# A change to a kernel

A Trainium2 kernel in Tile. Each change is traced through the code before it is run; then its result is given, and at the end why.

## The inputs

From the reference program:

~~~python
kernel_name = 'mk_seq_preln_d1_jaxref_r4_86b858'
def setup_inputs(seed: int=0):
    np.random.seed(seed)
    _w = jnp.asarray
    def _L0_attn_setup():
        import math
        import jax, jax.numpy as jnp
        import numpy as np
        N_EMBD = 256
        N_HEAD = 16
        HEAD_DIM = N_EMBD // N_HEAD
        def alibi_slopes(n_heads):
            start = 2.0 ** (-2.0 ** (-(math.log2(n_heads) - 3)))
            return np.array([start * start ** i for i in range(n_heads)], dtype=np.float32)
        key = jax.random.key(seed)
        k1, k2, k3 = jax.random.split(key, 3)
        B, T, C = (2, 512, N_EMBD)
        x = jax.random.normal(k1, (B, T, C), dtype=jnp.float32)
        w_attn = jax.random.normal(k2, (3 * C, C), dtype=jnp.float32) * (1.0 / math.sqrt(C))
        w_proj = jax.random.normal(k3, (C, C), dtype=jnp.float32) * (1.0 / math.sqrt(C))
        return {'x': x, 'w_attn': w_attn, 'w_proj': w_proj}
    _L0_attn_in = _L0_attn_setup()
    def _L0_ffn_setup():
        import jax, jax.numpy as jnp
        import numpy as np
        H = 16
        E = 8
        EPS = 1e-05
        def _layernorm(x, g, b):
            mu = jnp.mean(x, axis=-1, keepdims=True)
            var = jnp.mean(jnp.square(x - mu), axis=-1, keepdims=True)
            return (x - mu) * jax.lax.rsqrt(var + EPS) * g + b
        key = jax.random.key(seed)
        T, B, C = (256, 8, 256)
        ks = jax.random.split(key, 12)
        s = 0.02
        return {'x': jax.random.normal(ks[0], (T, B, C), jnp.float32), 'in_proj_w': jax.random.normal(ks[1], (3 * C, C), jnp.float32) * s, 'in_proj_b': jnp.zeros((3 * C,), jnp.float32), 'out_w': jax.random.normal(ks[2], (C, C), jnp.float32) * s, 'out_b': jnp.zeros((C,), jnp.float32), 'ln1_g': jnp.ones((C,), jnp.float32), 'ln1_b': jnp.zeros((C,), jnp.float32), 'router_w': jax.random.normal(ks[3], (E, C), jnp.float32) * s, 'router_b': jnp.zeros((E,), jnp.float32), 'w1': jax.random.normal(ks[4], (E, C, C), jnp.float32) * s, 'b1': jnp.zeros((E, C), jnp.float32), 'w2': jax.random.normal(ks[5], (E, C, C), jnp.float32) * s, 'b2': jnp.zeros((E, C), jnp.float32), 'ln2_g': jnp.ones((C,), jnp.float32), 'ln2_b': jnp.zeros((C,), jnp.float32)}
    _L0_ffn_in = _L0_ffn_setup()
    _d = {'L0_attn_x': _L0_attn_in['x'], 'L0_attn_w_attn': _L0_attn_in['w_attn'], 'L0_attn_w_proj': _L0_attn_in['w_proj'], 'L0_ffn_in_proj_w': _L0_ffn_in['in_proj_w'], 'L0_ffn_in_proj_b': _L0_ffn_in['in_proj_b'], 'L0_ffn_out_w': _L0_ffn_in['out_w'], 'L0_ffn_out_b': _L0_ffn_in['out_b'], 'L0_ffn_ln1_g': _L0_ffn_in['ln1_g'], 'L0_ffn_ln1_b': _L0_ffn_in['ln1_b'], 'L0_ffn_router_w': _L0_ffn_in['router_w'], 'L0_ffn_router_b': _L0_ffn_in['router_b'], 'L0_ffn_w1': _L0_ffn_in['w1'], 'L0_ffn_b1': _L0_ffn_in['b1'], 'L0_ffn_w2': _L0_ffn_in['w2'], 'L0_ffn_b2': _L0_ffn_in['b2'], 'L0_ffn_ln2_g': _L0_ffn_in['ln2_g'], 'L0_ffn_ln2_b': _L0_ffn_in['ln2_b']}
    _x0 = _d['L0_attn_x']
    _d['L0_attn_x'] = jax.random.normal(jax.random.fold_in(jax.random.key(seed), 1), (4, 1024, 256), dtype=_x0.dtype)
    del _x0
    return _d
~~~

## The kernel

This version passes the check below. Parts that the changes do not touch are left out, as marked.

~~~python
import math
from contextlib import ExitStack
import concourse.bass as bass
import concourse.tile as tile
from concourse import mybir
from concourse._compat import with_exitstack
F32 = mybir.dt.float32
BF16 = mybir.dt.bfloat16
I32 = mybir.dt.int32
AF = mybir.ActivationFunctionType
ALU = mybir.AluOpType
AX = mybir.AxisListType
PSUM = bass.MemoryType.PSUM
P = 128
B, T, C = 4, 1024, 256
H, D, E = 16, 16, 8
S = 32
G = H // 4
NT = T // P
CC = C // P
QC = 512
EPS = 1e-5
W = 256
PC = W // P
NC = T // W
VD = D + 1
VS = (H - 1) * VD + S + 1
PARTS = ((0, 1, 2, 3, 4, 5), (6, 7))
NOWHERE = 1 << 20
STEEP = -400.0
MASKED = -1e30
LEAST, MOST = 1e-15, 1e15
X_BUFS = 10
N_PROBS = 7
TURNED = 2
EARLY = 5
KQ_BUFS = 2
D_SLOT, E_SLOT = 5.6, 2.5
EXP_ZERO = -126 * math.log(2.0)
IDENT, MASK_Q, MASK_K, K_ROWS, SLOPES, Q_ROW, IOTA, EARLIER = (
    0, P, 2 * P, 3 * P, 3 * P + T, 3 * P + T + G, 3 * P + T + G + 1, 3 * P + T + G + 1 + E,
)
N_CONST = EARLIER + E * E
B_IN, B_OUT, G1, B1, G2, B2, RB = 0, 3 * C, 4 * C, 5 * C, 6 * C, 7 * C, 8 * C
N_ROWS = 8 * C + E
@with_exitstack
def general_layer(ctx: ExitStack, tc: tile.TileContext, x, wq, wk, wv, wp, w_in, w_out, w_r,
               w1, b1, w2, b2, rows, consts, pick, out):
    nc = tc.nc
    pool = lambda name, bufs, **k: tc.tile_pool(name=name, bufs=bufs, **k)
    keep = ctx.enter_context(pool("keep", 1))
    small = ctx.enter_context(pool("small", 4))
    con = keep.tile([P, N_CONST], F32, tag="con", name="con")
    xs = [keep.tile([P, NT, C], F32, tag=f"x{b}", name=f"x{b}") for b in range(B)]
# ... lines 55 to 61 left out
    def load(name, src, shape, engine=nc.sync, into=keep):
        t = into.tile(shape, F32, tag=name, name=name)
        engine.dma_start(t, src)
        return t
# ... lines 66 to 79 left out
    bf = keep.tile([P, 3 * P], BF16, tag="bf", name="bf")
# ... lines 81 to 83 left out
    pick_bf = keep.tile([E, E * P], BF16, tag="pick_bf", name="pick_bf")
    nc.vector.tensor_copy(pick_bf, pick_sb)
    eps = keep.tile([P, 1], F32, tag="eps", name="eps")
    nc.gpsimd.memset(eps, EPS)
    def row(at, n=C):
        return row_sb[:, at:at + n]
    def normalised(dst, src, n, name):
        stats = small.tile([P, NT, 6], F32, tag="stats", name=f"stats_{name}")
        mv = small.tile([P, NT, 2], F32, tag="mv", name=f"mv_{name}")
        rstd = small.tile([P, NT], F32, tag="rstd", name=f"rstd_{name}")
# ... lines 94 to 102 left out
    def flipped(dst, src, psum, tag, name, copy):
        for cc in range(CC):
            pt = psum.tile([P, QC], F32, tag=tag, name=f"{name}_{cc}")
            for i in range(4):
                nc.tensor.transpose(
                    pt[:, i * P:(i + 1) * P], src[:, i, cc * P:(cc + 1) * P], ident
                )
            copy(dst[:, cc], pt)
    with first as part:
# ... lines 112 to 114 left out
        ps_s = part.enter_context(pool("ps_s", 3, space=PSUM))
        ps_v = part.enter_context(pool("ps_v", 1, space=PSUM))
        ps_m = part.enter_context(pool("ps_m", 1, space=PSUM))
        values, lowest = [], []
        for n in range(2):
            v = pad.tile([P, NT, H, S], F32, tag=f"v{n}", name=f"v{n}")
# ... lines 121 to 123 left out
            m = pad.tile([P, NT, P], F32, tag=f"low{n}", name=f"low{n}")
# ... lines 125 to 127 left out
        def prepare(b):
            xt = act.tile([P, CC, T], F32, tag="xt", name=f"xt_{b}")
            turned[b] = xt
            for hf in range(2):
                xn = act.tile([P, half, C], F32, tag="xn", name=f"xn_{b}_{hf}")
# ... lines 133 to 141 left out
            for i in range(NT):
                pm = ps_m.tile([P, QC], F32, tag="m", name=f"vp_{b}_{i}")
# ... lines 144 to 154 left out
        def largest(b, g):
            name = f"{b}_{g}"
            xt = turned[b]
            qt = heads.tile([P, T], F32, tag="q", name=f"q_{name}")
            kt = heads.tile([P, T], F32, tag="k", name=f"k_{name}")
            for hf in range(T // QC):
                at = slice(hf * QC, (hf + 1) * QC)
                for w, t in ((wq_sb, qt), (wk_sb, kt)):
                    pm = ps_m.tile([P, QC], F32, tag="m", name=f"qkp_{name}")
# ... lines 164 to 179 left out
            part_low = small.tile([P, 2, NT, 4], F32, tag="part_low", name=f"low_{name}")
            nc.gpsimd.memset(part_low[:, 1, :half], 3e38)
            for i in range(NT):
                for c in range(i // half + 1):
                    own = c == i // half
                    width = (i % half + 1) * P if own else QC
                    for pair in range(2):
                        ps = ps_s.tile([P, 2, QC], F32, tag="s", name=f"sq_{name}")
# ... lines 188 to 208 left out
            for hf in range(2):
                pm = ps_m.tile([P, QC], F32, tag="m", name=f"mp_{name}")
# ... lines 211 to 218 left out
        def attend(b, g, ys):
# ... lines 220 to 222 left out
            for c in range(T // QC):
                n_k = half * (c + 1)
                pv = ps_v.tile([P, QC], F32, tag="v", name=f"pv_{name}")
                def weigh(kb, off, pair, pt):
                    for j in range(2):
                        h = 2 * pair + j
                        nc.tensor.matmul(
                            pv[h * S:(h + 1) * S, off:], vt[:, kb, 4 * g + h], pt[:, j, off:],
                            start=kb == 0, stop=kb == n_k - 1,
                        )
                waiting = []
                for kb in range(n_k):
                    own = kb >= half * c
                    off = (kb - half * c) * P if own else 0
                    for pair in range(2):
                        ps = ps_s.tile([P, 2, QC], F32, tag="s", name=f"sk_{name}")
# ... lines 239 to 248 left out
                        pt = probs.tile([P, 2, QC], F32, tag="p", name=f"p_{name}")
# ... lines 250 to 256 left out
                yt = act.tile([P, QC], F32, tag="yt", name=f"yt_{name}")
                nc.scalar.copy(yt, pv)
                pm = ps_m.tile([P, 4, 4, S], F32, tag="m", name=f"yp_{name}")
# ... lines 260 to 263 left out
                share = small.tile([P, 4, 4], F32, tag="share", name=f"share_{name}")
# ... lines 265 to 274 left out
        def project(b, ys):
            for c in range(T // QC):
                yc = act.tile([P, CC, QC], F32, tag="yc", name=f"yc_{b}_{c}", bufs=1)
                flipped(yc, ys[c], ps_m, "m", f"ycp_{b}_{c}", nc.vector.tensor_copy)
                for i in range(half):
                    pm = ps_m.tile([P, QC], F32, tag="m", name=f"op_{b}_{c}")
# ... lines 281 to 287 left out
        def ahead(b, g):
            if b < B:
                if g == 0:
                    yield from prepare(b)
                yield from largest(b, g)
        def steps(gen, n):
            for _ in range(n):
                if next(gen, gen) is gen:
                    return
        steps(ahead(0, 0), 1000)
        for b in range(B):
            ys = [
                act.tile([P, half, C], F32, tag="ys", name=f"ys_{b}_{c}", bufs=3)
# ... lines 301 to 308 left out
    with ExitStack() as part:
# ... lines 310 to 315 left out
        w1_sb = wts.tile([P, E, CC, C], F32, tag="w1", name="w1")
        w2_sb = wts.tile([P, E, CC, C], F32, tag="w2", name="w2")
# ... lines 318 to 321 left out
        def wide(a):
            return a.unsqueeze(1).to_broadcast([P, B] + list(a.shape)[1:])
        state = [dict() for _ in range(NT)]
        def front(i):
            st = state[i]
            u = act.tile([P, B, C], F32, tag="u", name=f"u_{i}", bufs=1)
            normalised(lambda t: u[:, t], lambda t: xs[t][:, i], B, f"u_{i}")
            ut = act.tile([P, CC, QC], F32, tag="ut", name=f"ut_{i}")
            flipped(ut, u, ps_t, "t", f"utp_{i}", nc.scalar.copy)
            nc.gpsimd.tensor_tensor(u, u, wide(row(B_OUT)), ALU.add)
            qkv = act.tile([P, B, 3 * C], F32, tag="qkv", name=f"qkv_{i}", bufs=1)
            for t in range(B):
                pq = ps_q.tile([P, 2 * QC], F32, tag="q", name=f"qkvp_{i}_{t}")
# ... lines 335 to 342 left out
            sc = act.tile([P, B, B, H], F32, tag="sc", name=f"sc_{i}")
            for t in range(B):
                pr = act.tile([P, B, C], F32, tag="pr", name=f"pr_{i}_{t}")
# ... lines 346 to 350 left out
            top = small.tile([P, B, H], F32, tag="top", name=f"top_{i}")
# ... lines 352 to 355 left out
            tot = small.tile([P, B, H], F32, tag="tot", name=f"tot_{i}")
# ... lines 357 to 359 left out
            ctx_ = act.tile([P, B, C], F32, tag="ctx", name=f"ctx_{i}", bufs=1)
            for t in range(B):
                pr = act.tile([P, B, C], F32, tag="pr", name=f"pv_{i}_{t}")
# ... lines 363 to 372 left out
            ct = act.tile([P, CC, QC], F32, tag="ut", name=f"ct_{i}")
            flipped(ct, ctx_, ps_t, "t", f"ctp_{i}", nc.scalar.copy)
            for t in range(B):
                pm = ps_t.tile([P, QC], F32, tag="t", name=f"ao_{i}_{t}")
# ... lines 377 to 382 left out
            h = act.tile([P, B, C], F32, tag="h", name=f"h_{i}")
# ... lines 384 to 387 left out
            ht = act.tile([P, CC, QC], F32, tag="ht", name=f"ht_{i}")
            flipped(ht, h, ps_t, "t", f"htp_{i}", nc.scalar.copy)
            pm = ps_t.tile([P, QC], F32, tag="t", name=f"rp_{i}")
# ... lines 391 to 396 left out
            key = small.tile([P, B, E], F32, tag="key", name=f"key_{i}")
            best = small.tile([P, B], F32, tag="best", name=f"best_{i}")
# ... lines 399 to 405 left out
            before = act.tile([P, B, E, E], F32, tag="before", name=f"before_{i}", bufs=1)
            equal = act.tile([P, B, E, E], F32, tag="equal", name=f"equal_{i}", bufs=1)
# ... lines 408 to 416 left out
            rank = small.tile([P, B, E], F32, tag="rank", name=f"rank_{i}")
# ... lines 418 to 422 left out
            hot = small.tile([P, B, E], BF16, tag="hot", name=f"hot_{i}")
            nc.vector.tensor_tensor(hot, iota, each_e(best), ALU.is_equal)
            pm = ps_t.tile([P, QC], F32, tag="t", name=f"hp_{i}")
# ... lines 426 to 429 left out
            hot_t = act.tile([E, QC], F32, tag="hot_t", name=f"hot_t_{i}")
            hot_bf = act.tile([E, QC], BF16, tag="hot_bf", name=f"hot_bf_{i}")
# ... lines 432 to 435 left out
        def experts(i):
# ... lines 437 to 439 left out
            for e in range(E):
                pb = ps_t.tile([P, QC], F32, tag="t", name=f"pick_{i}_{e}")
# ... lines 442 to 444 left out
                he = act.tile([P, CC, QC], F32, tag="he", name=f"he_{i}_{e}", bufs=E)
                for fc in range(CC):
                    ph = ps_h.tile([P, QC], F32, tag="h", name=f"hid_{i}_{e}_{fc}")
# ... lines 448 to 452 left out
                    ge = act.tile([P, QC], F32, tag="ge", name=f"ge_{i}_{e}_{fc}", bufs=3)
# ... lines 454 to 459 left out
            for t in range(B):
                po = ps_o.tile([P, QC], F32, tag="o", name=f"moe_{i}_{t}")
# ... lines 462 to 472 left out
            o = act.tile([P, B, C], F32, tag="o", name=f"o_{i}", bufs=1)
# ... lines 474 to 492 left out
def fast_layer(ctx: ExitStack, tc: tile.TileContext, odd, x, wq, wk, wv, wp, w_in, w_out, w_r,
               w1, b1, w2, b2, rows, consts, pick, out):
    nc = tc.nc
    pool = lambda name, bufs, **k: tc.tile_pool(name=name, bufs=bufs, **k)
# ... lines 497 to 500 left out
    fact = ctx.enter_context(pool("fact", 1))
# ... lines 502 to 508 left out
    ps_s = attention.enter_context(pool("ps_s", 2, space=PSUM))
    ps_v = attention.enter_context(pool("ps_v", 1, space=PSUM))
    def const(name, shape, dtype=F32, into=keep):
        return into.tile(shape, dtype, tag=name, name=name)
    def load(name, src, shape, engine=nc.sync, into=keep):
        t = const(name, shape, into=into)
        engine.dma_start(t, src)
        return t
    def bank(name):
        return ps_m.tile([P, QC], F32, tag="m", name=name)
    batches = [(c, b) for c in range(NC) for b in range(B)]
    xs = {}
    def load_x(n):
        c, b = batches[n]
        t = xpool.tile([P, PC, C], F32, tag="x", name=f"x_{c}_{b}")
        nc.sync.dma_start(
            t, x[b].rearrange("(n p) c -> p n c", p=P)[:, PC * c:PC * (c + 1)]
        )
        xs[c, b] = t
# ... lines 528 to 531 left out
    slotted = fact.tile([P, 2, CC, G * P], F32, tag="qkv", name="slotted")
# ... lines 533 to 542 left out
    mask = fact.tile([P, P], F32, tag="sc", name="mask")
# ... lines 544 to 551 left out
    for k, at in enumerate((G1, B1, B_OUT)):
        nc.sync.dma_start(columns[:, k], rows[at:at + C].rearrange("(c p) -> p c", p=P))
    row_sb = load("rows", rows[G1:].partition_broadcast(P), [P, N_ROWS - G1])
    def row(at, n=C):
        return row_sb[:, at - G1:at - G1 + n]
    def wide(a):
        return a.unsqueeze(1).to_broadcast([P, B] + list(a.shape)[1:])
# ... lines 559 to 563 left out
    pos = fact.tile([P, T], F32, tag="pr", name="pos", bufs=2)
# ... lines 565 to 570 left out
    values = [const(f"v{n}", [P, NT, VS], into=pad) for n in range(2)]
# ... lines 572 to 590 left out
    slots = [const(f"slots{g}", [P, T + W], into=pad) for g in range(G)]
    def key_rows(g, lo, hi, engine):
        engine.tensor_scalar(
            slots[g][:, lo:hi], pos[:, lo:hi], k_by[:, g:g + 1], is_one, ALU.mult, ALU.add
        )
        if g == 0:
            for i in range(lo // P, hi // P):
                late = slots[g][:, i * P + P // 2:(i + 1) * P]
                engine.tensor_scalar(late, late, at_block[:, i:i + 1], None, ALU.add)
    def query_rows(c, g):
        qt = slots[g][:, T:]
        nc.vector.tensor_scalar(qt, q_pos, float(c * W), other, ALU.add, ALU.mult)
        nc.vector.tensor_scalar(qt, qt, at_row, q_by[:, g:g + 1], ALU.add, ALU.mult)
        if g == 0:
            for n in range(PC):
                early = qt[:, n * P:n * P + P // 2]
                i = PC * c + n
                nc.vector.tensor_scalar(early, early, steep[:, i:i + 1], None, ALU.add)
    def norm_stats(src, n, name, tag=""):
        stats = small.tile([P, B, 6], F32, tag="stats" + tag, name=f"stats_{name}")
        mv = small.tile([P, B, 2], F32, tag="mv" + tag, name=f"mv_{name}")
        rstd = small.tile([P, B], F32, tag="rstd" + tag, name=f"rstd_{name}")
        for i in range(n):
            nc.vector.bn_stats(stats[:, i], src(i))
            nc.vector.bn_aggr(mv[:, i], stats[:, i])
        nc.vector.tensor_scalar(rstd[:, :n], mv[:, :n, 1], EPS, None, ALU.add)
        return mv, rstd
    def norm_root(rstd, n):
        nc.gpsimd.tensor_tensor(
            rstd[:, :n], rstd[:, :n], minus_half.to_broadcast([P, n]), ALU.pow
        )
    def norm_apply(dst, src, n, mv, rstd, name, scalar=False):
        if scalar:
            shift = small.tile([P, B], F32, tag="shift", name=f"shift_{name}")
# ... lines 625 to 636 left out
    k_of = [dram.tile([C, T - W], F32, tag=f"k_{b}", name=f"k_{b}") for b in range(B)]
    v_of = [dram.tile([P, NT - PC, VS], F32, tag=f"v_{b}", name=f"v_{b}") for b in range(B)]
    y_of = [dram.tile([G, P, W], F32, tag=f"y_{n}", name=f"y_{n}") for n in range(len(batches))]
    r_of = [dram.tile([H, W], F32, tag=f"r_{n}", name=f"r_{n}") for n in range(len(batches))]
    sums = const("sums", [P, len(batches), H * W // P])
    wqk = const("wqk", [P, 2, CC, C], into=pad)
    held = {}
    def x_norm(n, stage):
        c, b = batches[n]
        src = lambda i: xs[c, b][:, i]
        if stage == 0:
            held["norm", n] = norm_stats(src, PC, f"x_{n}", "_x")
        elif stage == 1:
            norm_root(held["norm", n][1], PC)
        else:
            xn = act.tile([P, PC, C], F32, tag="xn", name=f"xn_{n}")
            norm_apply(lambda i: xn[:, i], src, PC, *held.pop(("norm", n)), f"x_{n}")
            held["xn", n] = xn
    def turn(n):
        xn = held.pop(("xn", n))
        xt = act.tile([P, CC, W], F32, tag="xt", name=f"xt_{n}", bufs=2)
        pm = bank(f"xtp_{n}")
        for cc in range(CC):
            for i in range(PC):
                nc.tensor.transpose(
                    pm[:, cc * W + i * P:cc * W + (i + 1) * P],
                    xn[:, i, cc * P:(cc + 1) * P], ident,
                )
        nc.scalar.copy(xt.rearrange("p c w -> p (c w)"), pm)
        held["xt", n] = xt
    def project_qk(n, half):
# ... lines 668 to 676 left out
        kq = act.tile([P, 2, W], F32, tag=f"kq{half}", name=f"kq_{n}_{half}", bufs=KQ_BUFS)
# ... lines 678 to 698 left out
    def load_values(n):
        c, b = batches[n]
        if c:
            nc.sync.dma_start(values[b % 2][:, :PC * c], v_of[b][:, :PC * c])
# ... lines 703 to 716 left out
    def score(n, g, r):
# ... lines 718 to 720 left out
        own = r == c
        width = W + P if own else 2 * W
        ps = [ps_s.tile([P, 2, QC], F32, tag="s", name=f"sk_{name}_{k}") for k in range(2)]
        for k in range(2):
            kb = 2 * r + k
            off = P if own and k else 0
            for h in range(4):
                rows_ = slice(h * S, (h + 1) * S)
# ... lines 729 to 733 left out
        for pair in range(2):
            pt = probs.tile([P, 2, QC], F32, tag="p", name=f"p_{name}_{pair}")
# ... lines 736 to 739 left out
        if own:
            for pt in pts:
# ... lines 742 to 745 left out
                )
        return pts
    def weigh(n, g, r, pts):
        c, b = batches[n]
        vt = values[b % 2]
        own = r == c
        if r == 0 and g % 2 == 0:
            held["pv"] = ps_v.tile([P, 2, W], F32, tag="v", name=f"pv_{n}_{g}")
        pv = held["pv"][:, g % 2]
        for k in range(2):
            off = P if own and k else 0
            for h in range(4):
                at = (4 * g + h) * VD
                nc.tensor.matmul(
                    pv[h * S:(h + 1) * S, off:W], vt[:, 2 * r + k, at:at + S],
                    pts[h // 2][:, h % 2, k * W:(k + 1) * W - off],
                    start=r == 0 and k == 0, stop=own and k == 1,
                )
        if own and g % 2:
            yt = ends.tile([P, 2, W], F32, tag="yt", name=f"yt_{n}_{g}", bufs=2)
            nc.scalar.copy(yt, held["pv"])
            nc.sync.dma_start(y_of[n][g - 1:g + 1].rearrange("g p w -> p g w"), yt)
    def heads_of(n):
        return y_of[n].rearrange("g p w -> (g p) w").rearrange("(h s) w -> h s w", s=S)
    def load_sums(n):
        part_of_row = W * H // P
        nc.sync.dma_start(
            sums[:, n], heads_of(n)[:, D].rearrange("h (k w) -> h k w", w=part_of_row)
        )
    def invert(n):
        inverse = small.tile([P, H * W // P], F32, tag="inverse", name=f"inverse_{n}", bufs=2)
        nc.vector.reciprocal(inverse, sums[:, n])
        nc.sync.dma_start(
            r_of[n].rearrange("h (k w) -> (h k) w", w=H * W // P), inverse
        )
    def load_y(n, direct=False):
        yc = ends.tile([P, CC, W], F32, tag="yc", name=f"yc_{n}", bufs=2)
        su = ends.tile([P, CC, W], F32, tag="su", name=f"su_{n}", bufs=2)
        some = P // D
        for cc in range(CC):
            at = slice(some * cc, some * (cc + 1))
            per_head = heads_of(n)[at, D:D + 1] if direct else r_of[n][at].unsqueeze(1)
            nc.sync.dma_start(su[:, cc], per_head.to_broadcast([some, D, W]))
            nc.sync.dma_start(yc[:, cc], heads_of(n)[at, :D])
        held["y", n] = yc, su
    def divide(n, direct=False):
        yc, su = held["y", n]
        if direct:
            nc.vector.reciprocal(su, su)
        nc.vector.tensor_tensor(yc, yc, su, ALU.mult)
    def project(n):
        yc, _ = held.pop(("y", n))
        pm = bank(f"op_{n}")
        for i in range(PC):
            for cc in range(CC):
                nc.tensor.matmul(
                    pm[:, i * C:(i + 1) * C], yc[:, cc, i * P:(i + 1) * P], wp_sb[:, cc],
                    start=cc == 0, stop=cc == CC - 1,
                )
        at = xs[batches[n]].rearrange("p n c -> p (n c)")
        nc.vector.tensor_tensor(at, at, pm, ALU.add)
    def numbered(name, shape, pattern, up=0, base=0, dtype=F32, into=keep):
        n = const(name + "_i", shape, I32, into)
        nc.gpsimd.iota(n, pattern=pattern, base=base, channel_multiplier=up)
        if dtype is I32:
            return n
        t = const(name, shape, dtype, into)
        nc.vector.tensor_copy(t, n)
        return t
    lower = const("lower", [P, P], BF16)
    ones_bf = const("ones_bf", [P, P], BF16)
    one_e = const("one_e", [P, E])
    b_bf = [const(f"b{k}_bf", [P, C], BF16) for k in (1, 2)]
    in_bf = const("in_bf", [P, 3 * C + E], BF16)
    out_bf = const("out_bf", [P, C + E], BF16)
    given = [const(f"given{n}", [P, 2 * C]) for n in range(EARLY)]
    def prepare():
        nc.vector.tensor_scalar(lower, mask, -1.0, None, ALU.is_lt)
        nc.vector.memset(ones_bf, 1.0)
        nc.vector.memset(one_e, 1.0)
        for t in b_bf + [in_bf, out_bf]:
            nc.vector.memset(t, 0.0)
        for t in given:
            nc.gpsimd.memset(t, 0.0)
    class Part:
        def __init__(self, n):
            self.n, self.blocks = n, PARTS[n]
            self.scatters, self.group, self.placed = [], f"scatters{n}", 0
            self.cap = len(self.blocks) * B * P
            self.n_full = self.cap // P
            self.n_tiles = self.n_full + E - 2
        def prepare(self):
# ... lines 838 to 842 left out
            self.routed = dram.tile([places, 2], I32, tag=f"routed{n}", name=f"routed{n}")
            nowhere = fact.tile([P, 2 * places // P], I32, tag="qkv", name=f"nowhere{n}")
            nc.gpsimd.memset(nowhere, NOWHERE)
            nc.sync.dma_start(self.routed.rearrange("(p n) o -> p (n o)", p=P), nowhere)
            self.token = const(f"token{n}", [P, B, 2], I32)
            for k, n_pos in enumerate((len(self.blocks) * P, T)):
                t = numbered(f"token{n}_{k}", [P, B], [[n_pos, B]], up=1,
                             base=k * self.blocks[0] * P, dtype=I32)
                nc.gpsimd.tensor_copy(self.token[:, :, k], t)
            self.rows_of = dram.tile([self.cap, 2 * C], F32, tag=f"rows{n}", name=f"rows{n}")
# ... lines 853 to 867 left out
            tiles = table("tiles", [P, E])
# ... lines 869 to 901 left out
    def prepare_biases(stage):
        if stage == 0:
            b1_rows = fact.tile([E, C], F32, tag="sc", name="b1_rows")
            nc.sync.dma_start(
                b1_rows.rearrange("e (c p) -> e c p", p=P),
                b1.rearrange("p (e c) -> e c p", c=CC),
            )
            b2_rows = fact.tile([E, C], F32, tag="ctx", name="b2_rows")
            nc.sync.dma_start(b2_rows, b2)
            of_rows = ((b1_rows, [(b_bf[0], 0, C)]), (b2_rows, [(b_bf[1], 0, C)]))
        else:
            b_row = fact.tile([1, 4 * C], F32, tag="ctx", name="b_row")
            nc.sync.dma_start(b_row, rows[B_IN:B_IN + 4 * C].unsqueeze(0))
            of_rows = (b_row, [(in_bf, 0, 3 * C), (out_bf, 3 * C, C)]),
        for src, out_of in of_rows:
            n, width = src.shape
            rest = fact.tile([n, width], F32, tag="pr", name="rest", bufs=2)
            nc.vector.tensor_copy(rest, src)
            pieces = fact.tile([n, 3, width], BF16, tag="turned", name="pieces", bufs=TURNED)
            for k in range(3):
                nc.vector.tensor_copy(pieces[:, k], rest)
                for three, lo, size in out_of:
                    nc.sync.dma_start(three[k * n:(k + 1) * n, :size], pieces[:, k, lo:lo + size])
                if k < 2:
                    nc.vector.tensor_tensor(rest, rest, pieces[:, k], ALU.subtract)
    router = {}
    def prepare_router(stage):
        gain, shift, b_out = (columns[:, k].unsqueeze(2) for k in range(3))
        if stage == 0:
            router["weigh"] = const("weigh", [P, CC, E])
            nc.vector.tensor_tensor(
                router["weigh"], w_r_sb, gain.to_broadcast([P, CC, E]), ALU.mult
            )
            nc.vector.tensor_copy(w_in_sb[:, :, 3 * C:], router["weigh"])
            router["turned"] = fact.tile([P, CC, C], F32, tag="ctx", name="turned_w")
            pm = bank("turned_w")
            for oc in range(CC):
                for ic in range(CC):
                    nc.tensor.transpose(
                        pm[:, oc * C + ic * P:oc * C + (ic + 1) * P],
                        w_out_sb[:, ic, oc * P:(oc + 1) * P], ident,
                    )
            nc.scalar.copy(router["turned"].rearrange("p c f -> p (c f)"), pm)
            flat = router["flat"] = fact.tile(
                [P, 3, CC, P], F32, tag="turned", name="flat", bufs=TURNED
            )
            nc.vector.memset(flat[:, 0], 1.0)
            nc.vector.tensor_copy(flat[:, 1], b_out.to_broadcast([P, CC, P]))
            nc.vector.tensor_copy(flat[:, 2], shift.to_broadcast([P, CC, P]))
            return
        weigh_, flat, turned_w = router["weigh"], router["flat"], router["turned"]
        pm = bank("router")
        for ic in range(CC):
            for oc in range(CC):
                nc.tensor.matmul(
                    pm[:, ic * E:(ic + 1) * E], turned_w[:, oc, ic * P:(ic + 1) * P],
                    weigh_[:, oc], start=oc == 0, stop=oc == CC - 1,
                )
        for k, w in enumerate((weigh_, weigh_, w_r_sb)):
            for cc in range(CC):
                nc.tensor.matmul(
                    pm[:, (CC + k) * E:(CC + k + 1) * E], flat[:, k, cc], w[:, cc],
                    start=cc == 0, stop=cc == CC - 1,
                )
        nc.vector.tensor_copy(
            w_out_sb[:, :, C:], pm[:, :CC * E].rearrange("p (c e) -> p c e", e=E)
        )
        told = const("told", [P, 3, E])
        nc.vector.tensor_copy(
            told, pm[:, CC * E:(CC + 3) * E].rearrange("p (k e) -> p k e", e=E)
        )
        nc.vector.tensor_tensor(told[:, 2], told[:, 2], row(RB, E), ALU.add)
        router.update(total=told[:, 0], b_out=told[:, 1], rest=told[:, 2])
    def front(i, fact, more, last):
# ... lines 976 to 984 left out
        u_ = fact.tile([P, B, C + E], F32, tag="u", name=f"u_{i}", bufs=1 + more)
        u = u_[:, :, 0:C]
        norm_apply(lambda t: u[:, t], at_x, B, mv, rstd, f"u_{i}", scalar=last)
        def for_later(t):
            nc.vector.tensor_tensor(at_x(t), at_x(t), row(B2), ALU.add)
            nc.sync.dma_start(rows_of[:, t, C:2 * C], at_x(t))
        def flipped(src, name):
            dst = fact.tile(
                [P, CC, QC], F32, tag="turned", name=f"{name}_{i}", bufs=TURNED if more else 2
            )
            for cc in range(CC):
# ... lines 996 to 1000 left out
                if cc and not last:
                    nc.vector.tensor_copy(dst[:, cc], pt)
                else:
                    nc.scalar.copy(dst[:, cc], pt)
            return dst
        yield "D", 2.4
        ut = flipped(u, "ut")
# ... lines 1008 to 1010 left out
        left_x[i // PC] += 1
        yield "DQ" if more else "D", 2.8
        qkv = fact.tile([P, B, 3 * C + E], F32, tag="qkv", name=f"qkv_{i}")
        for t in range(B):
            for lo, hi in ((0, QC), (QC, 3 * C + E)):
                pq = bank(f"qkvp_{i}_{t}")[:, :hi - lo]
                for cc in range(CC):
# ... lines 1018 to 1020 left out
                    )
                nc.tensor.matmul(pq, ones_bf, in_bf[:, lo:hi], start=False, stop=True)
                if lo and not last:
                    nc.vector.tensor_copy(qkv[:, t, lo:hi], pq)
                else:
                    nc.scalar.copy(qkv[:, t, lo:hi], pq)
            if t < B - 1:
                yield "d", 2.8
# ... lines 1029 to 1032 left out
        sc = fact.tile([P, B, B, H], F32, tag="sc", name=f"sc_{i}")
        for t in range(B):
            yield "E", 2.4
            pr = fact.tile([P, B, C], F32, tag="pr", name=f"pr_{i}_{t}", bufs=2)
            nc.vector.tensor_tensor(pr, wide(qkv[:, t, 0:C]), qkv[:, :, C:2 * C], ALU.mult)
            nc.vector.tensor_reduce(
                sc[:, t], pr.rearrange("p s (h d) -> p s h d", d=D), AX.X, ALU.add
            )
        yield "E", 1.1
        over_s = lambda a: a.rearrange("p t s h -> p t h s")
        top = small.tile([P, B, H], F32, tag="top", name=f"top_{i}", bufs=1)
        each_s = lambda a: a.unsqueeze(2).to_broadcast([P, B, B, H])
        nc.vector.tensor_reduce(top, over_s(sc), AX.X, ALU.max)
        nc.vector.tensor_tensor(sc, sc, each_s(top), ALU.subtract)
        nc.scalar.activation(sc, sc, AF.Exp, scale=1.0 / math.sqrt(D))
        yield "P", 1.6
        tot = small.tile([P, B, H], F32, tag="tot", name=f"tot_{i}", bufs=1)
        nc.vector.tensor_reduce(tot, over_s(sc), AX.X, ALU.add)
        nc.vector.reciprocal(tot, tot)
        nc.vector.tensor_tensor(sc, sc, each_s(tot), ALU.mult)
        ctx_ = fact.tile([P, B, C], F32, tag="ctx", name=f"ctx_{i}")
        for t in range(B):
            yield "E", 2.3
            pr = fact.tile([P, B, C], F32, tag="pr", name=f"pv_{i}_{t}", bufs=2)
            nc.vector.tensor_tensor(
                pr.rearrange("p s (h d) -> p s h d", d=D),
                qkv[:, :, 2 * C:3 * C].rearrange("p s (h d) -> p s h d", d=D),
                sc[:, t].unsqueeze(3).to_broadcast([P, B, H, D]),
                ALU.mult,
            )
            nc.vector.tensor_tensor(pr[:, 0:2], pr[:, 0:2], pr[:, 2:4], ALU.add)
            nc.vector.tensor_tensor(ctx_[:, t], pr[:, 0], pr[:, 1], ALU.add)
        if more:
            held.pop(("qkv",))
        yield "D", 2.4
        ct = flipped(ctx_, "ct")
        yield "D", 1.8
        for t in range(B):
            pm = bank(f"ao_{i}_{t}")[:, :C + E]
            for cc in range(CC):
# ... lines 1073 to 1075 left out
                )
            nc.tensor.matmul(pm, ones_bf, out_bf, start=False, stop=True)
            nc.vector.tensor_tensor(u_[:, t], u_[:, t], pm, ALU.add)
            if t == 1:
                yield "d", 1.8
        yield "E", 2.6
        taken = small.tile([P, B, E], F32, tag="taken", name=f"taken_{i}", bufs=2)
# ... lines 1083 to 1088 left out
        key = small.tile([P, B, E], F32, tag="key", name=f"key_{i}", bufs=2)
        best = small.tile([P, B], F32, tag="best", name=f"best_{i}", bufs=2)
# ... lines 1091 to 1099 left out
        before = fact.tile([P, B, E, E], F32, tag="before", name=f"before_{i}")
        equal = fact.tile([P, B, E, E], F32, tag="equal", name=f"equal_{i}")
        their = key.unsqueeze(2).to_broadcast([P, B, E, E])
# ... lines 1103 to 1111 left out
        rank = small.tile([P, B, E], F32, tag="rank", name=f"rank_{i}", bufs=2)
# ... lines 1113 to 1117 left out
        hot = small.tile([P, B, E], BF16, tag="hot", name=f"hot_{i}", bufs=2)
# ... lines 1119 to 1138 left out
        to = small.tile([P, B], I32, tag="to", name=f"to_{i}")
        with nc.allow_low_precision(reason="whole numbers below 2**24"):
            nc.vector.tensor_reduce(to, rank, AX.X, ALU.add)
        here = small.tile([P, E], F32, tag="here", name=f"here_{i}")
        nc.vector.tensor_reduce(here, hot.rearrange("p t e -> p e t"), AX.X, ALU.add)
        nc.vector.tensor_tensor(part.so_far, part.so_far, here, ALU.add)
        me = small.tile([P, B, 2], I32, tag="me", name=f"me_{i}")
# ... lines 1146 to 1166 left out
    class Tile:
        def __init__(self, part, j):
            self.part, self.j, self.name = part, j, f"{part.n}_{j}"
        def find(self):
# ... lines 1171 to 1176 left out
            self.who = small.tile([P, 2], I32, tag="who", name=f"who_{self.name}", bufs=24)
            read = nc.sync.dma_start(self.who, part.routed[bass.ds(first, P), :])
            for ins in part.scatters:
                tc.add_manual_dep(
# ... lines 1181 to 1186 left out
        def gather(self, hx):
            part = self.part
            self.hx = hx
            nc.gpsimd.indirect_dma_start(
                out=self.hx, out_offset=None, in_=part.rows_of[:, :],
                in_offset=bass.IndirectOffsetOnAxis(ap=self.who[:, 0:1], axis=0),
                bounds_check=part.cap - 1, oob_is_err=False,
            )
        def turn(self, src, name):
            pt = late["ps"].tile([P, CC, P], F32, tag="t", name=f"{name}p_{self.name}", bufs=2)
            for cc in range(CC):
                nc.tensor.transpose(pt[:, cc], src[:, cc * P:(cc + 1) * P], ident)
            t = late["work"].tile([P, CC, P], F32, tag=name, name=f"{name}_{self.name}")
            nc.scalar.copy(t, pt)
            return t
        def layer(self, po, src, w, b, with_=None):
            for cc in range(CC):
                nc.tensor.matmul(
                    po, src[:, cc], w[:, bass.ds(self.at + cc * C, C)],
                    start=cc == 0, stop=False,
                )
            if with_ is not None:
                nc.tensor.matmul(po, ident, with_, start=False, stop=False)
            sel = self.part.chosen[:, self.j:self.j + 1].to_broadcast([P, P])
            nc.tensor.matmul(po, sel, b, start=False, stop=True)
        def stages(self):
            work, j, name = late["work"], self.j, self.name
            mt = self.turn(self.hx[:, :C], "mt")
            yield
            self.at = nc.values_load(
                self.part.at_w[0:1, j:j + 1], engines=[mybir.EngineType.PE],
                min_val=0, max_val=(E - 2) * CC * C,
                skip_runtime_bounds_check_because="an expert is 1 to E - 1",
            )
            ph = late["ps"].tile([P, C], F32, tag="h", name=f"hid_{name}")
            self.layer(ph, mt, late["w1"], b_bf[0])
            ge = work.tile([P, C], F32, tag="ge", name=f"ge_{name}")
            nc.scalar.activation(ge, ph, AF.Gelu)
# ... lines 1225 to 1227 left out
            if late["n_oe"] % 2 == 0:
                late["oe"] = late["ps"].tile([P, 2, C], F32, tag="o", name=f"oe_{name}", bufs=2)
            self.v = late["oe"][:, late["n_oe"] % 2]
            late["n_oe"] += 1
            self.layer(self.v, gt, late["w2"], b_bf[1], self.hx[:, :C])
    def finish_tiles(two):
        n, name = len(two), two[0].name
# ... lines 1235 to 1238 left out
        for k, t in enumerate(two):
            o = late["work"].tile([P, C], F32, tag="o", name=f"o_{t.name}", bufs=4)
# ... lines 1241 to 1259 left out
    class Experts:
        def __init__(self):
            self.step, self.found, self.fetched = 0, [], []
            self.n_fetched = self.n_finished = 0
            self.under_way, self.done, self.finishing = [], [], []
# ... lines 1265 to 1277 left out
        def left(self):
            return (len(tiles_to_do) + len(self.found) + len(self.fetched)
                    + len(self.under_way) + len(self.done) + len(self.finishing))
        def advance(self):
# ... lines 1282 to 1303 left out
        def __init__(self, stages):
            self.stages, self.slot, self.was = stages, -9, None
            self.next()
        def next(self):
            self.kind = next(self.stages, "end")
            if self.kind != "end":
                self.kind, self.cost = self.kind
    queue, running = [], []
    slot = [0]
    to_load, left_x = [], [0] * NC
    def load_next():
        while to_load and (
            to_load[0] < X_BUFS or left_x[(to_load[0] - X_BUFS) // B] == PC
        ):
            load_x(to_load.pop(0))
    def start_fronts():
        while queue and len(running) < 2:
            running.append(Running(queue.pop(0)))
    def take_E(cost=0.0, most=E_SLOT):
        slot[0] += 1
        start_fronts()
        for it in list(running):
            if it.kind in ("E", "P") and it.slot < slot[0] - (it.kind == "P"):
                if cost and cost + it.cost > most:
                    continue
                cost += it.cost
                it.slot, it.was = slot[0], "E"
                it.next()
                if it.kind == "end":
                    running.remove(it)
    def take_D(cost):
        slot[0] += 1
        for it in list(running):
            while it.kind[0] in "Dd":
                if it.kind == "DQ" and ("qkv",) in held:
                    break
                if it.kind != "d" or it.slot < slot[0]:
                    if it.slot >= slot[0] - (it.was == "E"):
                        break
                if cost and cost + it.cost > D_SLOT:
                    break
                if it.kind == "DQ":
                    held["qkv",] = True
                cost += it.cost
                it.slot, it.was = slot[0], "D"
                it.next()
# ... lines 1350 to 1353 left out
    of_E, of_D = {}, {}
    def at_E(k, what):
        of_E.setdefault(k, []).append(what)
    def at_D(k, cost, what):
        of_D.setdefault(k, []).append((cost, what))
    def slots_of(n, half):
        return lambda: [fill_slots(n, 2 * half + k) for k in range(2)]
    for n, (c, b) in enumerate(batches):
        q = begins[n - 1] if n else -2
        e = begins[n + 1]
        if n > 2:
            at_E(2 * begins[n - 3], lambda n=n: to_load.append(n))
        for k in range(3):
            at_E(2 * q - 7 + k, lambda n=n, k=k: x_norm(n, k))
        at_D(q - 2, 0.9, lambda n=n: turn(n))
        at_D(q, 1.7, lambda n=n: project_qk(n, 0))
        at_D(q + 1, 1.7, lambda n=n: project_qk(n, 1))
        at_D(q + 2, 1.7, lambda n=n: value(n))
        if n > 1:
            at_E(2 * q + 1, lambda n=n: load_values(n))
        if n < n_batch - 1:
            at_E(2 * e + 3, lambda n=n: load_sums(n))
            at_E(2 * e + 5, lambda n=n: invert(n))
            at_E(2 * e + 6, lambda n=n: load_y(n))
            at_E(2 * e + 9, lambda n=n: divide(n))
            at_D(e + 5, 1.7, lambda n=n: project(n))
        if b == B - 1 and c < NC - 1:
            at_E(2 * e + 11, lambda c=c: queue.extend(
                front(PC * c + i, fact, 1, False) for i in range(PC)
            ))
    def more_rows():
        nc.vector.tensor_scalar(q_by, q_by, -4.0, at_row, ALU.mult, ALU.add)
        for g in range(G):
            query_rows(0, g)
    def clear_values():
        for v in values:
            nc.gpsimd.memset(v, 0.0)
            nc.gpsimd.memset(
                v[:, :, 0:H * VD].rearrange("p n (h d) -> p n h d", d=VD)[:, :, :, D:VD], 1.0
            )
    at_E(-8, more_rows)
    at_E(-4, clear_values)
    for g in range(G):
        at_E(-8, lambda g=g: key_rows(g, 0, W, nc.vector if g else nc.gpsimd))
        at_E(1 + g, lambda g=g: key_rows(g, W, T, nc.vector if g else nc.gpsimd))
    at_E(-2, lambda: [fill_slots(0, g) for g in range(2)])
    at_E(-1, lambda: [fill_slots(0, g) for g in range(2, G)])
    at_E(4, prepare)
    for k, p in enumerate(parts):
        at_E(6 + 2 * k, p.prepare)
    at_E(10, lambda: prepare_biases(0))
    at_E(11, lambda: prepare_biases(1))
    at_D(6, 1.0, lambda: prepare_router(0))
    at_D(7, 1.5, lambda: prepare_router(1))
    def E_slot(k, most=E_SLOT):
        for what in of_E.pop(k, ()):
            what()
        load_next()
        take_E(0.0, most)
        if parts[0].placed == len(PARTS[0]):
            experts.fetch()
    def D_slot(p):
        todo = of_D.pop(p, ())
        for _, what in todo:
            what()
        take_D(sum(cost for cost, _ in todo))
    nc.scalar.copy(
        wqk[:, 0].rearrange("p c (h d) -> p (c h) d", d=D),
        slotted[:, 0].rearrange("p c (h s) -> p (c h) s", s=S)[:, :, :D],
    )
    nc.gpsimd.tensor_copy(
        wqk[:, 1].rearrange("p c (h d) -> p (c h) d", d=D),
        slotted[:, 1].rearrange("p c (h s) -> p (c h) s", s=S)[:, :, :D],
    )
# ... lines 1428 to 1431 left out
    rounds = [
        (n, g, r) for n, (c, b) in enumerate(batches) for g in range(G) for r in range(c + 1)
    ]
    waiting, to_fill = [], []
    def score_next(k):
        n, g, r = rounds[k]
        waiting.append((n, g, r, score(n, g, r)))
        if r == batches[n][0] and n < n_batch - 1:
            to_fill.append((n + 1, g))
    def fill():
        while to_fill:
            fill_slots(*to_fill.pop(0))
# ... lines 1444 to 1456 left out
    attention.close()
    tail = ctx.enter_context(pool("tail", 1))
    work = ctx.enter_context(pool("work", 2))
    ps_x = ctx.enter_context(pool("ps_x", 1, space=PSUM))
    fact_2 = ctx.enter_context(pool("fact_2", 1))
    w1_sb = const("w1", [P, E - 1, CC, C], into=tail)
    w2_sb = const("w2", [P, E - 1, CC, C], into=tail)
# ... lines 1464 to 1483 left out
    queue.extend(
        front(PC * (NC - 1) + k, f, 1 - k, True) for k, f in enumerate((fact, fact_2))
    )
    good = ends.tile([P, n_batch * H * W // P], F32, tag="yc", name="good", bufs=2)
    n_good = small.tile([P, 1], F32, tag="n_good", name="n_good")
    n_bad = small.tile([P, 1], BF16, tag="n_bad", name="n_bad")
    def check_sums():
        flat = sums.rearrange("p a b -> p (a b)")
        nc.vector.tensor_scalar(good, flat, LEAST, None, ALU.is_ge)
        nc.vector.scalar_tensor_tensor(good, flat, MOST, good, ALU.is_le, ALU.mult)
        nc.vector.tensor_reduce(n_good, good, AX.X, ALU.add)
        nc.vector.tensor_scalar(
            n_bad, n_good, -1.0, float(n_batch * H * W // P), ALU.mult, ALU.add
        )
    at_E(2 * p + 30, check_sums)
    while queue or running or experts.left() or of_E or of_D:
        p += 1
# ... lines 1501 to 1510 left out
def tile_layer(ctx: ExitStack, tc: tile.TileContext, *args):
    nc = tc.nc
    flag = ctx.enter_context(tc.tile_pool(name="flag", bufs=1))
    odd = flag.tile([P, 1], I32, tag="odd", name="odd")
    fast_layer(tc, odd, *args)
    again = nc.values_load(
        odd[0:1, 0:1], min_val=0, max_val=1,
        skip_runtime_bounds_check_because="a comparison's result",
    )
    with tc.If(again > 0):
        general_layer(tc, *args)
def _constants():
# ... lines 1523 to 1539 left out
    pick = np.repeat(np.eye(E, dtype=np.float32), P, axis=1)
    return con, pick
def kernel(**inputs):
    import numpy as np
# ... lines 1544 to 1546 left out
    def turned(w):
        return w.T.reshape(CC, P, -1).transpose(1, 0, 2)
    def slotted(w):
        wide = np.zeros((H, S, C), w.dtype)
        wide[:, :D] = w.reshape(H, D, C)
        return turned(wide.reshape(H * S, C))
    w_attn = a["L0_attn_w_attn"]
    con, pick = _constants()
    arrays = {
        "x": a["L0_attn_x"],
        "wq": slotted(w_attn[:C]),
        "wk": slotted(w_attn[C:2 * C]),
        "wv": turned(w_attn[2 * C:]),
        "wp": turned(a["L0_attn_w_proj"]),
# ... lines 1561 to 1576 left out
    args = [
        nc.dram_tensor(k, v.shape, mybir.dt.from_np(v.dtype), kind="ExternalInput").ap()
        for k, v in arrays.items()
    ]
    args.append(nc.dram_tensor("out_0_dram", (B, T, C), F32, kind="ExternalOutput").ap())
    with tile.TileContext(nc) as tc:
        tile_layer(tc, *args)
    r = run_bass_kernel_spmd(nc, [arrays], core_ids=[0])
    return r.results[0]["out_0_dram"]
~~~

## The check

Each version is built for the chip and then run in the instruction-level simulator with its race detector on. The run must end, and the outputs must be finite and agree with the reference within bounds. A version can fail by a data race, a semaphore race, a deadlock, NaN or inf, wrong values, a read of memory that it has not written, or a refusal by the build. The simulator fills memory that was never written with NaN and refuses most reads of bytes that still belong to an earlier tile. Tile gives a tile its slot at its first write; tiles of one tag take their slots in the order in which the code first writes them, while other ready work may be reordered; a deadlock over slots is found when the kernel is built. The race detector takes semaphore waits and drains, with what follows from them, as order. Queue order serves between TensorE's matmuls and transposes, except in the row-tile case below; on another engine it does not order a compute instruction's write after an earlier compute instruction's read, whatever the distance. It also counts as data races, when nothing orders them, two engines on one PSUM bank and 32-partition quadrant, reads included; two matmuls from different row tiles of one tiling mode into one bank and quadrant; and two Pool instructions in which different Q7 cores both read or both write the same 16 partitions, the cores being counted from each operand's start partition. A wait on an engine's compute instruction covers its earlier compute instructions. Most reads of SBUF or PSUM bytes last written under another tensor's name are refused, padding included.

## Change 1, to the kernel above

~~~diff
--- before.py
+++ after.py
@@ -901,18 +901,21 @@
     tiles_to_do = []
     def prepare_biases(stage):
         if stage == 0:
-            b1_rows = fact.tile([E, C], F32, tag="sc", name="b1_rows")
+            b1_rows = fact.tile([E, C], F32, tag="equal", name="b1_rows")
             nc.sync.dma_start(
                 b1_rows.rearrange("e (c p) -> e c p", p=P),
                 b1.rearrange("p (e c) -> e c p", c=CC),
             )
-            b2_rows = fact.tile([E, C], F32, tag="ctx", name="b2_rows")
+            b2_rows = fact.tile([E, C], F32, tag="before", name="b2_rows")
             nc.sync.dma_start(b2_rows, b2)
-            of_rows = ((b1_rows, [(b_bf[0], 0, C)]), (b2_rows, [(b_bf[1], 0, C)]))
-        else:
             b_row = fact.tile([1, 4 * C], F32, tag="ctx", name="b_row")
             nc.sync.dma_start(b_row, rows[B_IN:B_IN + 4 * C].unsqueeze(0))
-            of_rows = (b_row, [(in_bf, 0, 3 * C), (out_bf, 3 * C, C)]),
+            held["biases"] = (
+                (b1_rows, [(b_bf[0], 0, C)]), (b2_rows, [(b_bf[1], 0, C)]),
+                (b_row, [(in_bf, 0, 3 * C), (out_bf, 3 * C, C)]),
+            )
+            return
+        of_rows = held["biases"][stage - 1:stage]
         for src, out_of in of_rows:
             n, width = src.shape
             rest = fact.tile([n, width], F32, tag="pr", name="rest", bufs=2)
@@ -1385,14 +1388,21 @@
         nc.vector.tensor_scalar(q_by, q_by, -4.0, at_row, ALU.mult, ALU.add)
         for g in range(G):
             query_rows(0, g)
-    def clear_values():
-        for v in values:
-            nc.gpsimd.memset(v, 0.0)
-            nc.gpsimd.memset(
-                v[:, :, 0:H * VD].rearrange("p n (h d) -> p n h d", d=VD)[:, :, :, D:VD], 1.0
-            )
+    def clear_values(v):
+        nc.gpsimd.memset(v, 0.0)
+        nc.gpsimd.memset(
+            v[:, :, 0:H * VD].rearrange("p n (h d) -> p n h d", d=VD)[:, :, :, D:VD], 1.0
+        )
+    def compact_weights():
+        for k, copy in enumerate((nc.scalar.copy, nc.gpsimd.tensor_copy)):
+            copy(
+                wqk[:, k].rearrange("p c (h d) -> p (c h) d", d=D),
+                slotted[:, k].rearrange("p c (h s) -> p (c h) s", s=S)[:, :, :D],
+            )
+    clear_values(values[0])
+    at_E(-10, lambda: clear_values(values[1]))
+    at_E(-9, compact_weights)
     at_E(-8, more_rows)
-    at_E(-4, clear_values)
     for g in range(G):
         at_E(-8, lambda g=g: key_rows(g, 0, W, nc.vector if g else nc.gpsimd))
         at_E(1 + g, lambda g=g: key_rows(g, W, T, nc.vector if g else nc.gpsimd))
@@ -1401,8 +1411,8 @@
     at_E(4, prepare)
     for k, p in enumerate(parts):
         at_E(6 + 2 * k, p.prepare)
-    at_E(10, lambda: prepare_biases(0))
-    at_E(11, lambda: prepare_biases(1))
+    for k, at in enumerate((3, 13, 15, 17)):
+        at_E(at, lambda k=k: prepare_biases(k))
     at_D(6, 1.0, lambda: prepare_router(0))
     at_D(7, 1.5, lambda: prepare_router(1))
     def E_slot(k, most=E_SLOT):
@@ -1417,14 +1427,6 @@
         for _, what in todo:
             what()
         take_D(sum(cost for cost, _ in todo))
-    nc.scalar.copy(
-        wqk[:, 0].rearrange("p c (h d) -> p (c h) d", d=D),
-        slotted[:, 0].rearrange("p c (h s) -> p (c h) s", s=S)[:, :, :D],
-    )
-    nc.gpsimd.tensor_copy(
-        wqk[:, 1].rearrange("p c (h d) -> p (c h) d", d=D),
-        slotted[:, 1].rearrange("p c (h s) -> p (c h) s", s=S)[:, :, :D],
-    )
     for p in range(-6, 0):
         E_slot(2 * p)
         D_slot(p)
~~~

### Trace

1. The diff, in order.
   - `prepare_biases` stage 0: `b1_rows` moves from tag "sc" to "equal", `b2_rows` from "ctx" to "before". `b_row` keeps "ctx" but is loaded at stage 0. The triple goes into `held["biases"]`; later stages take one entry each.
   - `clear_values` takes one tile. `values[0]` is cleared at once, `values[1]` at E slot -10, both formerly at -4.
   - `compact_weights` holds the two `wqk` copies, now at E slot -9.
   - Bias stages move from E 10 and 11 to E 3, 13, 15 and 17.
   - The two direct `wqk` copies before the `range(-6, 0)` loop are removed.

2. Stage indexing. `held["biases"][stage - 1:stage]` gives [0:1] at stage 1 (b1), [1:2] at stage 2 (b2) and [2:3] at stage 3 (`b_row`). The schedule `enumerate((3, 13, 15, 17))` maps k = 0, 1, 2, 3 onto those slots, and `lambda k=k` binds k. Each element is a (src, out_of) pair, as the loop unpacks. No printed code pops the key "biases". The loop variable `at` is rebound in the enclosing function, but the printed nested functions that use `at` bind their own. Indexing holds.

3. Sizes of the retagged tiles. `b1_rows` and `b2_rows` are [8, 256] F32, or 1024 bytes per partition. `equal` and `before` are [P, 4, 8, 8] F32, 4·8·8·4 = 1024 bytes. `b_row` is 4·256·4 = 4096 bytes and `ctx_` is 4·256·4 = 4096. No tag grows, so space is unchanged.

4. Tag "ctx". `b_row` is first written by a DMA at E 3. `router["turned"]` is traced at D 6, between E 12 and E 13, in the same tag of pool "fact" with one buffer. Yet `nc.vector.tensor_copy(rest, src)` reads `b_row` only at E 17. Is the slot handed over while `b_row` is still needed, or does a cycle form? The release of `b_row` depends on all its accessors, so the ScalarE copy into `router["turned"]` must follow the E 17 copy. No overwrite is possible; the cycle remains to be tested.

5. What the E 17 copy needs: `b_row` landed, and a slot in "pr" (two buffers). The printed users of "pr" up to E 17, in order, are `pos`, rest 1 (E 13), rest 2 (E 15), rest 3 (E 17). `pos` is printed as read by `key_rows`, last at E 4. Whether `q_pos` is a view of it is left out, so both cases count.
   - If `pos` frees, rest 1 and rest 2 use two slots, and rest 3 needs only one earlier user released. Rest 1 is released once `pieces` 1 is made.
   - If `pos` stays, one slot serves rest 1, rest 2 and rest 3 in turn, so `pieces` 2 must be made as well.

6. What the pieces need: tag "turned", two buffers. Code order is `flat` (D 6), `pieces` 1 (E 13), `pieces` 2 (E 15), `pieces` 3 (E 17). `flat` is written by a memset and by copies of `columns`; none reads `router["turned"]`. So `flat` can take a slot while the ScalarE copy is held back. It keeps that slot until the D 7 matmuls, which do wait for `router["turned"]`. `pieces` 1 takes the other slot and gives it up after three DMAs; `pieces` 2 can reuse it. Then rest 2 is released, rest 3 is written, `b_row` is released and `router["turned"]` can be written. Even with one "pr" slot the chain ends.

7. PSUM in that interval. `bank("turned_w")` keeps a ps_m slot until the delayed ScalarE copy. `bank("router")` starts with matmuls that read `turned_w`, so the "m" tiles written later in the code wait behind it. Does the bias chain need any "m" bank? Its instructions are the VectorE copies and subtractions on rest and `pieces`, plus DMAs into `b_bf`, `in_bf` and `out_bf`. None touches PSUM or attention data. Attention work may be delayed, but no edge returns from it to rest 3. Ready work may be reordered past held instructions, so trace order alone does not close a circle either.

8. Tags "equal" and "before". `b1_rows` is read at E 13 and `b2_rows` at E 15. The printed later users are in `front`, queued after all four batches of c = 0, well past E 17. Those writes wait for releases that need only step 6's chain. Parts of setup and `Part.prepare` are left out and could use these tags; nothing printed shows it.

9. Tag "sc". `mask` is read by `prepare` at E 4 into `lower`, and `b1_rows` no longer follows it. Dropping a user adds no dependency.

10. Destinations of the bias DMAs. `prepare` at E 4 memsets `b_bf`, `in_bf` and `out_bf` before the first transfer at E 13; Tile's tracking orders write after write. The destination rows run k·n to (k+1)·n: 0 to 24 for n = 8, 0 to 3 for n = 1. Each `pieces[:, k]` is fully written before its DMA. Consumers sit in `front` and in `Tile.layer`, later than E 17, so the weaker start slot does not expose zeros.

11. `wqk`. The loop starts at p = -6; its last line is left out, but existing jobs at odd slots such as -1 need an odd slot per p. E -9 then follows D -5. The first user is `project_qk(0, 0)` at D(q) with q = -2, traced after E -4, so the writes precede the reads. `wqk[:, 0]` goes to ScalarE and `wqk[:, 1]` to GpSimd, with the removed code's exact slices; both operands are in SBUF, which both engines may use. `nowhere` in tag "qkv" comes at E 6 and 8, after the `slotted` reads, and waits for their release.

12. `values`. `values[0]` is zeroed before any E slot and `values[1]` at E -10. The first batch's `value` job is at D 0 and the next at `begins[0] + 2`; `load_values` begins with n = 2. No printed writer precedes the memsets, so the earlier time wipes nothing. The two memsets of one tile overlap on GpSimd: each Q7 core serves its own 16 partitions in both, as the Trainium skill's GPSIMD Engine Reference states, so no core crosses another's bytes. Tile still carries the write-after-write edge. Their adjacent order is unchanged inside the function.

13. Moved removals carry no explicit waits: the code writes none, and Tile derives semaphores anew from the accesses. The DMA loads at E 3 wait for their slots and the VectorE reads wait for those DMAs.

14. Weighing. The riskiest access is `b_row`, kept alive in the single "ctx" slot from E 3 to E 17 across the D 6 request for `turned_w`. It closes because `nc.vector.tensor_copy(rest, src)` depends on neither `turned_w`, `bank("router")` nor anything behind them, and "turned" has a second buffer. A slot deadlock through an unseen setup tile is the main remaining risk. The forecast is that the version passes.

Verdict before the run: it passes the check (chance of passing: 77 in 100).

### Result

The version deadlocked.

~~~text
DeadlockException: Deadlock detected!
Tile turned_w_938 (needed by I-944, InstTensorCopy from kernel.py::947) is waiting for a slot of tag 'ctx' of pool 'fact' (bufs=1); all of that tag's slots are held by b_row_489.
Tile sk_3_2_0_0_1023 (needed by I-1025, InstMatmult from kernel.py::729) is waiting for a slot of tag 's' of pool 'ps_s' (bufs=2); all of that tag's slots are held by sk_3_1_0_0_961, sk_3_1_0_1_962.
If the tiles on a line above must be live at the same time, raise bufs= for their tag or give some of them another tag.
  line 1584, in kernel: with tile.TileContext(nc) as tc:
~~~

## Trying a fix

The first line says that `turned_w`, first written by the ScalarE copy in `prepare_router(0)`, waits for the one "ctx" slot of pool "fact", held by `b_row`. The change loads `b_row` at E 3 but reads it in `tensor_copy(rest, src)` only at E 17, while `turned_w` is requested at D 6. The earlier request thus waits for a later read. The second line has `sk_3_2_0_0` waiting for both "s" slots, held by the `sk_3_1_0` tiles. Their readers are left out; likely they are ScalarE exponentials stuck behind that copy, so scores stop before the E 17 read is reached. Step 4 saw the hold, and steps 6 and 7 trusted reordering to end it. A repair must place `b_row`'s last read before D 6. Taking it first, at E 11, needs no space or other tag. "equal" and "before" have no printed user between.

~~~diff
--- before.py
+++ after.py
@@ -912,6 +912,6 @@
             nc.sync.dma_start(b_row, rows[B_IN:B_IN + 4 * C].unsqueeze(0))
             held["biases"] = (
+                (b_row, [(in_bf, 0, 3 * C), (out_bf, 3 * C, C)]),
                 (b1_rows, [(b_bf[0], 0, C)]), (b2_rows, [(b_bf[1], 0, C)]),
-                (b_row, [(in_bf, 0, 3 * C), (out_bf, 3 * C, C)]),
             )
             return
@@ -1412,5 +1412,5 @@
     for k, p in enumerate(parts):
         at_E(6 + 2 * k, p.prepare)
-    for k, at in enumerate((3, 13, 15, 17)):
+    for k, at in enumerate((3, 11, 15, 17)):
         at_E(at, lambda k=k: prepare_biases(k))
     at_D(6, 1.0, lambda: prepare_router(0))
~~~

Stage 1 now splits `b_row` at E 11, after the E 4 memsets and before D 6, so "ctx" passes to `turned_w` in code order, as it did before the change. Sizes and buffer counts stay the same. The first `pieces` tile precedes `flat`; the later two can reuse the other "turned" slot. `b1_rows` and `b2_rows` keep tags next used by the fronts. A second deadlock hidden by the first, over "pr" or "turned", is the main remaining risk and looks small. Chance of passing: 86 in 100.

The patched version passed the check.

The run confirms that reading `b_row` at E 11 ends the slot deadlock; the patched version was not run on a chip. It cures the fault for the check and keeps the load at E 3. "A repair must place `b_row`'s last read before D 6" was too strict: the message also names a larger `bufs=` for the tag, or another tag for one of the tiles, and neither was tried. It gives up the late place of `b_row`'s split, and moves those of `b1_rows` and `b2_rows` to E 15 and E 17. What held the "s" tiles remains a guess at left-out lines. The two hunks ran only together.

## Why change 1 failed

The rule, from the code and the message: the one buffer of a tag was requested while its holder's last read stood later in the code, behind work on its engine's queue that needs the waiting write. The run that failed does not name what kept the E 17 copy from being placed. Before the change, E 10 and E 11 each loaded and read their "ctx" tile within one call, ahead of the request at D 6.

On a chip. The build stops while the instructions are being ordered, so no program exists and nothing reaches a chip.

The trace in hindsight. Step 4 found the exact pair. Step 7 went wrong: "Ready work may be reordered past held instructions, so trace order alone does not close a circle either." It was taken for granted that the E 17 copy would be placed while I-944 waited.

Step 7 also looked only at what the bias chain's instructions use, and not at what precedes them on their queues. Between D 6 and E 17 stands the VectorE copy into `w_out_sb[:, :, C:]` at D 7, which needs the router matmuls and through them `turned_w`. The bias DMAs also share `nc.sync` with the attention stores. Either could hold the chain if engine order is kept; whether either did is not shown.

Step 6's "the chain ends" and step 7's "no edge returns from it to rest 3" left out the same queue order, and step 14 repeated the closure. Steps 5 and 6 showed only that data and slots permit an order, not that the order on the engines' queues does. The patched version needs no such reordering for "ctx".

To carry over. When a change loads a tile early and reads it late in a one-buffer tag, look for another first write to that tag placed between the two in the code. Do not close such a case by assuming that the later read will be moved ahead of the waiting write.
